# A change to a kernel

A Trainium2 kernel in raw Bass. Each change is traced through the code before it is run; then its result is given, and at the end why.

## The inputs

From the reference program:

~~~python
kernel_name = 'mk_macaron_d1_jaxref_r8_b32a26'
_drawn_inputs = setup_inputs
def setup_inputs(seed: int=0):
    np.random.seed(seed)
    _w = jnp.asarray
    def _L0_attn_setup():
        import jax, jax.numpy as jnp
        import numpy as np
        D_MODEL = 256
        N_HEADS = 16
        HEAD_DIM = D_MODEL // N_HEADS
        ROPE_THETA = 10000.0
        BATCH = 2
        SEQ_LEN = 256
        def _apply_rope(x):
            S = x.shape[2]
            inv_freq = 1.0 / ROPE_THETA ** (jnp.arange(0, HEAD_DIM, 2, dtype=jnp.float32) / HEAD_DIM)
            t = jnp.arange(S, dtype=jnp.float32)
            freqs = jnp.outer(t, inv_freq)
            cos = jnp.cos(freqs)
            sin = jnp.sin(freqs)
            x1 = x[..., 0::2]
            x2 = x[..., 1::2]
            rot = jnp.stack([x1 * cos - x2 * sin, x1 * sin + x2 * cos], axis=-1)
            return rot.reshape(x.shape)
        key = jax.random.key(seed)
        ks = jax.random.split(key, 5)
        scale = 1.0 / np.sqrt(D_MODEL)
        x = jax.random.normal(ks[0], (BATCH, SEQ_LEN, D_MODEL), dtype=jnp.float32)
        Wq = jax.random.normal(ks[1], (D_MODEL, D_MODEL), dtype=jnp.float32) * scale
        Wk = jax.random.normal(ks[2], (D_MODEL, D_MODEL), dtype=jnp.float32) * scale
        Wv = jax.random.normal(ks[3], (D_MODEL, D_MODEL), dtype=jnp.float32) * scale
        Wo = jax.random.normal(ks[4], (D_MODEL, D_MODEL), dtype=jnp.float32) * scale
        return {'x': x, 'Wq': Wq, 'Wk': Wk, 'Wv': Wv, 'Wo': Wo}
    _L0_attn_in = _L0_attn_setup()
    def _L0_ffn_setup():
        import jax, jax.numpy as jnp
        import numpy as np
        EPS = 1e-08
        def _bit_quant(w):
            scale = jnp.maximum(jnp.mean(jnp.abs(w)), EPS)
            w_ternary = jnp.clip(jnp.round(w / scale), -1.0, 1.0)
            return w + jax.lax.stop_gradient(w_ternary - w)
        key = jax.random.key(seed)
        k = jax.random.split(key, 5)
        emb, dff = (256, 1024)
        B, S = (4, 256)
        x = jax.random.normal(k[0], (B, S, emb), dtype=jnp.float32)
        w1 = jax.random.normal(k[1], (dff, emb), dtype=jnp.float32) * 0.02
        b1 = jax.random.normal(k[2], (dff,), dtype=jnp.float32) * 0.02
        w2 = jax.random.normal(k[3], (emb, dff), dtype=jnp.float32) * 0.02
        b2 = jax.random.normal(k[4], (emb,), dtype=jnp.float32) * 0.02
        return {'x': x, 'w1': w1, 'b1': b1, 'w2': w2, 'b2': b2}
    _L0_ffn_in = _L0_ffn_setup()
    _d = {'L0_attn_x': _L0_attn_in['x'], 'L0_attn_Wq': _L0_attn_in['Wq'], 'L0_attn_Wk': _L0_attn_in['Wk'], 'L0_attn_Wv': _L0_attn_in['Wv'], 'L0_attn_Wo': _L0_attn_in['Wo'], 'L0_ffn_w1': _L0_ffn_in['w1'], 'L0_ffn_b1': _L0_ffn_in['b1'], 'L0_ffn_w2': _L0_ffn_in['w2'], 'L0_ffn_b2': _L0_ffn_in['b2']}
    _x0 = _d['L0_attn_x']
    _d['L0_attn_x'] = jax.random.normal(jax.random.fold_in(jax.random.key(seed), 1), (16, 256, 256), dtype=_x0.dtype)
    del _x0
    return _d
def setup_inputs(seed=0):
    import zlib
    import numpy as np
    out = dict(_drawn_inputs(seed))
    spreads = {}
    factors = {'L0_attn_Wq': 8.0,
     'L0_attn_Wk': 8.0,
     'L0_attn_Wv': 8.0,
     'L0_attn_Wo': 8.0,
     'L0_ffn_b1': 8.0,
     'L0_ffn_b2': 200.0}
    for name, (base, spread) in spreads.items():
        noise = np.random.default_rng([zlib.crc32(name.encode()), seed]).standard_normal(out[name].shape)
        drawn = base * np.exp(spread * noise) if base else spread * noise
        out[name] = jnp.asarray(drawn.astype(out[name].dtype))
    for name, factor in factors.items():
        out[name] = (out[name] * factor).astype(out[name].dtype)
    return out
~~~

## The kernel

This version passes the check below. Parts that the changes do not touch are left out, as marked.

~~~python
import concourse.bass as bass
from concourse import mybir
from collections import namedtuple
from contextlib import ExitStack
import numpy as np
F32 = mybir.dt.float32
F32R = mybir.dt.float32r
BF16 = mybir.dt.bfloat16
ALU = mybir.AluOpType
ACT = mybir.ActivationFunctionType
AX = mybir.AxisListType
P = 128
BATCH, SEQ, D, F, HEADS = 16, 256, 256, 1024, 16
HD = D // HEADS
KC = D // P
FC = F // P
# ... lines 17 to 19 left out
CHUNKS = TILES // CT
LAST = CHUNKS - 1
# ... lines 22 to 30 left out
PARTS = 3
# ... lines 32 to 38 left out
def macaron_kernel(nc, x, w1t, b1, w2t, b2, wqk, wv, wo, rope_cos, rope_sin, out):
    ctx = ExitStack()
    with ctx:
        def sb(name, shape, dt=F32):
            return ctx.enter_context(nc.sbuf_tensor(name, shape, dt))
        def bank(name):
            return ctx.enter_context(nc.psum_tensor(name, [P, 512], F32))
        def sem(name):
            return ctx.enter_context(nc.semaphore(name))
# ... lines 48 to 53 stand in the diff
        b1c = sb("b1c", [P, FC])
        b2h = sb("b2h", [P, D])
        wqk_hi, wqk_lo = sb("wqk_hi", [P, KC, 2 * D], F32R), sb("wqk_lo", [P, KC, 2 * D], F32R)
        wv_hi, wv_lo = sb("wv_hi", [P, KC, D], F32R), sb("wv_lo", [P, KC, D], F32R)
        wo_hi, wo_lo = sb("wo_hi", [P, KC, D], F32R), sb("wo_lo", [P, KC, D], F32R)
        cos_t = sb("cos_t", [P, SEQ])
        sin_t = sb("sin_t", [P, 2, SEQ])
        ident = sb("ident", [P, P])
        ident_b = sb("ident_b", [P, P], BF16)
        mask_qk = sb("mask_qk", [P, P], BF16)
        mask_kq = sb("mask_kq", [P, P], BF16)
        ones_mean = sb("ones_mean", [P, P])
        att_t = [sb(f"att_t{n}", [P, KC, SEQ], F32R) for n in ("_hi", "_lo")]
# ... lines 67 to 80 left out
        w1_in, w2_in = [sem(f"w1_in{k}") for k in range(KC)], sem("w2_in")
        bias_in, attw_in, x_in = sem("bias_in"), sem("attw_in"), sem("x_in")
        const_ready, b2_ready = sem("const_ready"), sem("b2_ready")
        attw_hi, attw_lo = sem("attw_hi"), sem("attw_lo")
        s_fold, s_fold2, s_tot, s_mean, s_thr, s_low1, s_low, s_quant = (sem(n) for n in (
            "w1_fold", "w2_fold", "w_tot", "w_mean", "w_thr", "w1_low", "w2_low", "w_quant"))
        ln_stat, ln_mom, ln_rstd, xn_ready = (sem(n) for n in (
            "ln_stat", "ln_mom", "ln_rstd", "xn_ready"))
        xt_ps, xt_hi_s, xt_lo_s = sem("xt_ps"), sem("xt_hi_s"), sem("xt_lo_s")
        h_ready, g_ready, ghi_s, ghi_act, glo_s = sem("h_ready"), sem("g_ready"), sem("ghi_s"), sem("ghi_act"), sem("glo_s")
        y_ready, y_done, xb_ready = sem("y_ready"), sem("y_done"), sem("xb_ready")
        out_s, wo_done = sem("out_s"), sem("att_wo_done")
        by_cos, by_sin, rot, rest = (sb(n, [P, 2, 2 * SEQ]) for n in ("by_cos", "by_sin", "rot", "rest"))
        few = by_cos[0:PARTS, 0, :].bitcast(BF16)
        fence_q, fence_k, minus_rows = (few[:, i * SEQ:(i + 1) * SEQ] for i in range(3))
# ... lines 96 to 101 stand in the diff
        def normaliser(pool, step, done, n, tiles):
            t = slice(0, tiles)
# ... lines 104 to 107 left out
            pool.tensor_tensor(apart[:, t], apart[:, t], apart[:, t], ALU.mult).then_inc(step, 1)
            pool.tensor_scalar(variance[:, t], both[:, t, 1], 4.0 / D, 4.0 * LN_EPS, ALU.mult, ALU.add).then_inc(step, 1)
# ... lines 110 to 119 left out
        def ln_stats(c):
            for t in range(CT):
                nc.vector.bn_stats(stats[:, t, :], res[:, CT * c + t, :]).then_inc(ln_stat, 1)
        def ln_apply(dve, c, n):
            dve.wait_ge(ln_rstd, 2 * n + 2)
            for t in range(CT):
                nc.vector.tensor_scalar(xn[:, t, :], res[:, CT * c + t, :], mean[:, t:t + 1], rstd[:, t:t + 1],
                                        ALU.subtract, ALU.mult).then_inc(xn_ready, 1)
        def transpose_x(pe, n):
            pe.wait_ge(xn_ready, CT * n + CT)
            pe.wait_ge(xt_lo_s, KC * n)
# ... lines 131 to 134 left out
        def round_xt(act, n, hi=xt_hi):
            for k in range(KC):
                act.wait_ge(xt_ps, KC * n + k + 1)
# ... lines 138 to 143 left out
        def hidden(c, f, to, x=(xt_hi, xt_lo)):
# ... lines 145 to 178 left out
        def feed_forward(phase):
# ... lines 180 to 183 left out
            with ExitStack() as stack:
                def sb(name, shape, dt=F32):
                    return stack.enter_context(nc.sbuf_tensor(name, shape, dt))
                if phase == 0:
                    g, g_hi, g_lo = sb("g0", [P, FC, CN]), sb("g_hi0", [P, FC, CN], F32R), sb("g_lo0", [P, FC, CN], F32R)
                    last_hi, last_lo = (sb(n, [P, KC, CN], F32R) for n in ("xt_last_hi", "xt_last_lo"))
                    w1f, w2f = sb("w1f", [P, KC, F]), sb("w2f", [P, FC, D])
                    wqk_f, wv_f, wo_f = sb("wqk_f", [P, KC, 2 * D]), sb("wv_f", [P, KC, D]), sb("wo_f", [P, KC, D])
                    b2f = sb("b2f", [P, D])
                    raw = [w1f[:].rearrange("p c f -> p (c f)"), w2f[:].rearrange("p c f -> p (c f)")]
                    tern = [w1q[:].rearrange("p c f -> p (c f)"), w2q[:].rearrange("p c f -> p (c f)")]
# ... lines 195 to 201 stand in the diff
                    nc.scalar.activation(g[:, f, :], of[:], ACT.Gelu, bias=b1c[:, f:f + 1]).then_inc(g_ready, 1)
                def cast_by_act(act, gc, f):
                    act.wait_ge(g_ready, 4 + FC * gc + f + 1)
                    nc.scalar.copy(g_hi[:, f, :], g[:, f, :]).then_inc(ghi_act, 1)
                def cast_by_dve(dve, gc, f):
                    dve.wait_ge(g_ready, 4 + FC * gc + f + 1)
# ... lines 208 to 218 left out
                def threshold(m):
                    nc.vector.wait_ge(s_mean, m + 1)
                    nc.vector.tensor_scalar(thr[:, m, 0:1], y_bank[m][:, 0:1], QUANT_EPS, 0.5, ALU.max, ALU.mult).then_inc(s_thr, 1)
                    nc.vector.wait_ge(s_thr, 2 * m + 1)
                    nc.vector.tensor_scalar(thr[:, m, 1:2], thr[:, m, 0:1], -1.0, None, ALU.mult).then_inc(s_thr, 1)
# ... lines 224 to 286 left out
                def vector(dve, of_last=None):
                    if phase == 0:
# ... lines 289 to 299 left out
                        for half in range(2):
# ... lines 301 to 304 left out
                            dve.wait_ge(s_low1, half + 1)
# ... lines 306 to 321 left out
                    def turn_first():
                        for rows in rows_in:
                            dve.wait_ge(rows, 48)
                        for t in range(2):
                            dve.wait_ge(turning.qk_ready, t + 1)
                            rope_products(nc, turning, banks[t], t, cos_t, sin_t).then_inc(turning.rope_s, 1)
                        for t in range(2):
                            dve.wait_ge(turning.top_s, t + 1)
                            nc.vector.tensor_tensor(rest[:, t, :], rot[:, t, :], parts[0][:, t, 0, :], ALU.subtract)\
                                .then_inc(turning.rest_s, 1)
                    def chunk(c, following, ahead, begun=0):
                        gc, n = c + base, c + norm + 1
# ... lines 334 to 340 stand in the diff
                        for f in range(FC):
                            if first and f < 2:
                                ternary_w2(f)
                            if closing and f == FC // 2 + 1:
                                split_xt(dve, n)
                            if f in BY_DVE and not first and f >= begun:
                                cast_by_dve(dve, gc, f)
                            if f > begun:
# ... lines 349 to 374 stand in the diff
                    if phase == 0:
                        dve.wait_ge(x_in, 32)
                        ln_stats(1)
                        chunk(0, 1, 2)
                        with dve.Fori(1, LAST - 1) as c:
                            chunk(c, c + 1, c + 2)
                        chunk(LAST - 1, LAST, 0)
# ... lines 382 to 389 stand in the diff
                    dve.wait_ge(y_done, CT * (base + CHUNKS) + 2)
                def scalar(act, of_last=None):
                    if phase == 0:
                        act.preload_act_table(ACT.Gelu)
                        act.sem_inc(g_ready, 4)
                        with nc.allow_non_contiguous_dma(reason="b1 is 4 KiB in all"):
                            act.dma_start(b1c[:], b1.rearrange("(c p) -> p c", p=P)).then_inc(bias_in, 16)
                        act.dma_start(b2f[:], b2.partition_broadcast(P)).then_inc(bias_in, 16)
                    def chunk(c, more, to=xt_hi, begun=0):
                        gc = c + base
                        first = phase == 0 and isinstance(c, int) and c == 0
                        closing = phase == 0 and isinstance(c, int) and c == LAST
                        of = from_zero if begun else in_turn
                        for f in range(begun, FC):
                            gelu(act, gc, f, of[f])
                            if first and f > 0 or f - 1 in BY_ACT and f > begun:
                                cast_by_act(act, gc, f - 1)
                            if closing and f == FC // 2 - 1:
                                round_xt(act, c + norm + 1)
                        if first or FC - 1 in BY_ACT:
                            cast_by_act(act, gc, FC - 1)
                        if closing:
                            for t in range(2):
                                act.wait_ge(turning.rot_s, t + 1)
                                nc.scalar.copy(parts[0][:, t, 0, :], rot[:, t, :]).then_inc(turning.top_s, 1)
                            for t in range(2):
# ... lines 416 to 421 stand in the diff
                        act.wait_ge(w2_in, 32)
                        for k in range(4):
# ... lines 424 to 427 left out
                    if phase == 0:
                        chunk(0, True)
                        act.wait_ge(attw_in, 80)
                        for hi, _, full, _ in att_weights:
                            nc.scalar.copy(hi[:], full[:]).then_inc(attw_hi, 1)
                        with act.Fori(1, LAST - 1) as c:
                            chunk(c, True)
# ... lines 435 to 442 stand in the diff
                    def mean_of(m):
                        pe.wait_ge(s_tot, m + 1)
                        nc.tensor.matmul(y_bank[m][:, 0:1], ones_mean[:], wtot[:, m:m + 1], start=True, stop=True)\
                          .then_inc(s_mean, 1)
                    def first_qk(n):
                        pe.wait_ge(xt_hi_s, KC * n + KC)
                        pe.wait_ge(xt_lo_s, KC * n + KC)
                        for t in range(2):
                            qk_products(nc, banks[t], t, (wqk_hi, wqk_lo), [part[:, :, 0:SEQ] for part in (xt_hi, xt_lo)])\
                                .then_inc(turning.qk_ready, 1)
                    def chunk(c, more):
# ... lines 454 to 456 left out
                        opening = phase == 1 and isinstance(c, int) and c == 0
                        into = from_zero if opening else in_turn
                        closing = phase == 0 and isinstance(c, int) and c == LAST
                        pe.wait_ge(xt_hi_s, KC * n + KC)
                        pe.wait_ge(xt_lo_s, KC * n + KC)
                        for f in range(FC):
                            if closing and f == FC // 2:
                                transpose_x(pe, n + 1)
                            if f == 2 and first:
                                mean_of(1)
                            if f == FC // 2 and first:
# ... lines 468 to 475 stand in the diff
                                pe.wait_ge(g_ready, FC * gc + f + 1)
                            hidden(gc, f, into[f], (last_hi, last_lo) if closing else (xt_hi, xt_lo))
                        def second(t, f):
                            to = (y_bank + h_bank if closing else y_bank + y_bank)[t]
# ... lines 480 to 482 left out
                            if f == FC - 1:
                                last.then_inc(y_ready, 1)
                        if first:
                            pe.wait_ge(s_quant, 3)
                        if closing:
# ... lines 488 to 494 stand in the diff
                            pe.wait_ge(glo_s, FC * gc + f + 1)
                            for t in range(2):
# ... lines 497 to 502 stand in the diff
                            else:
                                pe.wait_ge(y_done, CT * gc + t + 1)
                            for f in range(FC):
                                second(t, f)
                    if phase == 0:
                        pe.wait_ge(const_ready, 14)
                        mean_of(0)
                        transpose_x(pe, 0)
                        pe.wait_ge(s_quant, 1)
# ... lines 512 to 524 stand in the diff
        after = feed_forward(1)
        block = ctx.enter_context(nc.Block())
# ... lines 527 to 547 left out
        def _(pe):
            before.tensor(pe)
            attend.tensor(pe)
            after.tensor(pe, attend.helpers)
Q_RUNS = ((0, 0, 2), (2, 0, 3), (5, 0, 1))
K_RUNS = ((0, 0, 3), (3, 0, 1), (4, 0, 2))
STORES = 16 * len(Q_RUNS)
# ... lines 555 to 561 stand in the diff
        self.p, self.known = p, pairs is None
        self.par = p % 2 if self.known else par
        self.pairs = pairs
    def has(self, n, least=0, most=BATCH - 1):
        return not self.known or least <= self.p + n <= most
    def parity(self, n):
        return (self.par + n) % 2
    def turn(self, n):
        return (self.p + n) // 2 if self.known else self.pairs + (self.par + n) // 2
def periods(loop, step):
# ... lines 572 to 575 left out
    with loop(0, times) as i:
        for k in range(2):
            p = start + k
            for h in range(2):
                step(Period(2 * i + p, p % 2, i + p // 2), h)
    for p in range(start + 2 * times, AFTER):
        for h in range(2):
# ... lines 583 to 589 stand in the diff
        for n, (i, a, k) in enumerate(PASSES):
            last = nc.tensor.matmul(to[:, e * SEQ:(e + 1) * SEQ], w[i][:, k, (2 * t + e) * P:(2 * t + e + 1) * P],
                                    x[a][:, k, :], start=n == 0, stop=n == len(PASSES) - 1)
    return last
def rope_products(nc, turning, bank, t, cos_t, sin_t):
# ... lines 595 to 597 left out
    for e in range(2):
        last = nc.vector.tensor_tensor(turning.by_sin[:, t, e * SEQ:(e + 1) * SEQ], q[:, 1 - e, :], sin_t[:, e, :], ALU.mult)
    return last
def store_turned(sp, turning, b, par, t, runs):
    for slot, part, n in runs:
# ... lines 603 to 609 stand in the diff
    s_ring, t_ring, o_bank, mixed = banks[0:3], banks[3:5], banks[5], banks[6:8]
    mt_bank = s_ring[2]
# ... lines 612 to 620 stand in the diff
    with ExitStack() as ctx:
        def sb(name, shape, dt=F32):
            return ctx.enter_context(nc.sbuf_tensor(name, shape, dt))
# ... lines 624 to 631 stand in the diff
        m_parts = sb("m_parts", [P, QT, P // HALF, HALF], BF16)
# ... lines 633 to 676 stand in the diff
        def sync(sp):
            def load(p, h):
                b, par = p.p + 2, p.parity(2)
                if p.has(0):
                    sp.wait_ge(t_ready, UNITS * p.p + 6 * h + 6)
                heads = slice(HALF * h, HALF * h + HALF)
# ... lines 683 to 688 left out
            def store(p, t, runs):
                b, par = p.p + 3, p.parity(3)
                sp.wait_ge(low_s, 2 * b + t + 1)
                store_turned(sp, turning, b, par, t, runs)
            def max_rows(p, h):
# ... lines 694 to 724 stand in the diff
                if p.has(1):
# ... lines 726 to 729 left out
            for t, runs in enumerate((Q_RUNS, K_RUNS)):
# ... lines 731 to 736 stand in the diff
                pool.wait_ge(v_done, b + 1)
                if p.has(-1):
                    pool.wait_ge(pv_done, 2 * p.p)
                pool.tensor_copy(v_pad[par][:, :, :, 0:HD],
                                 v_all[:, bass.ts(b, QT), :].rearrange("p t (h e) -> p t h e", e=HD)).then_inc(vp_ready, 1)
            def split_max(p, h):
                n = 2 * (p.p + 1) + h
                pool.wait_ge(s_done, UNITS * (p.p + 1) + 6 * h + 6)
                if p.has(0) or h:
                    pool.wait_ge(mt_ps, n)
                pool.tensor_tensor(m_parts[:, :, 0, :], mx[:, h, :, :], zero[:], ALU.add).then_inc(max_s, 1)
                pool.wait_ge(max_s, 4 * n + 1)
                pool.tensor_tensor(max_rest[:], mx[:, h, :, :], m_parts[:, :, 0, :], ALU.subtract).then_inc(max_s, 1)
                pool.wait_ge(max_s, 4 * n + 2)
                pool.tensor_tensor(m_parts[:, :, 1, :], max_rest[:], zero[:], ALU.add).then_inc(max_s, 1)
                pool.wait_ge(max_s, 4 * n + 3)
                pool.tensor_tensor(m_parts[:, :, 2, :], max_rest[:], m_parts[:, :, 1, :], ALU.subtract).then_inc(max_s, 1)
            def rotate(p, t):
# ... lines 755 to 758 left out
                pool.tensor_tensor(rot[:, t, :], by_cos[:, t, :], by_sin[:, t, :], ALU.add).then_inc(rot_s, 1)
            def low(p, t):
                b, par = p.p + 3, p.parity(3)
                pool.wait_ge(mid_s, 2 * b + t + 1)
                pool.tensor_tensor(parts[par][:, t, 2, :], rest[:, t, :], parts[par][:, t, 1, :], ALU.subtract).then_inc(low_s, 1)
# ... lines 764 to 767 left out
            def step(p, h):
                opening = p.known and p.p == FIRST
# ... lines 770 to 797 left out
        def vector(dve, then):
            def maxima(p, h, units=range(6)):
                b = p.p + 1
                for n in (6 * h + i for i in units):
                    g, u = n // 3, n % 3
                    dve.wait_ge(s_ready, UNITS * b + n + 1)
                    if n == 6 * h and p.has(0):
                        dve.wait_ge(max_s, 4 * (2 * (b - 1) + h) + 2)
# ... lines 806 to 811 left out
                    nc.vector.tensor_reduce(o, i, AX.X, ALU.max).then_inc(s_done, 1)
            def statistics(pair):
                for t in range(CT):
                    nc.vector.bn_stats(stats[:, t, :], res[:, CT * pair + t, :]).then_inc(stat_s, 1)
            def normalise(p):
# ... lines 817 to 820 left out
                for t in range(QT):
                    n = QT * par + t
                    nc.vector.tensor_scalar(xn[:, n, :], res[:, QT * b + t, :], mean[:, n:n + 1], rstd[:, n:n + 1],
                                            ALU.subtract, ALU.mult).then_inc(xn_s, 1)
            def rope(p):
                b = p.p + 3
                for t in range(2):
# ... lines 828 to 830 left out
                    rope_products(nc, turning, mixed[t], t, cos_t, sin_t).then_inc(rope_s, 1)
            def take_rest(p, t):
                b, par = p.p + 3, p.parity(3)
                dve.wait_ge(top_s, 2 * b + t + 1)
# ... lines 835 to 843 stand in the diff
                nc.vector.tensor_tensor(lo, mixed[0][:].rearrange("p (k n) -> p k n", k=KC), hi.bitcast(F32), ALU.subtract)\
                  .then_inc(xt_lo_s, 1)
            def step(p, h):
                opening = p.known and p.p == FIRST
                last = p.known and p.p == BATCH
# ... lines 849 to 856 stand in the diff
                    if p.has(4, 2):
                        normalise(p)
                    if p.known and p.p == BATCH - 2:
                        dve.wait_ge(wo_done, 3)
# ... lines 861 to 865 left out
                    if p.known and p.p == BATCH - 1:
                        ln_stats(1)
                    if p.has(3) and not opening:
                        rope(p)
                    if p.known and p.p == BATCH - 2:
# ... lines 871 to 880 stand in the diff
                    if p.par == 1 and p.has(5, 2, BATCH - 2) and not opening:
                        statistics(p.turn(5))
                    if last:
# ... lines 884 to 897 stand in the diff
            dve.sem_inc(wo_done, 1)
# ... lines 899 to 910 stand in the diff
                    if n == 6 * h and (p.has(-1) or h):
                        act.wait_ge(pv_done, 2 * p.p + h)
                    act.wait_ge(t_ready, UNITS * p.p + n + 1)
                    nc.scalar.activation(probs[g % 2][:, 512 * u:512 * u + 512], t_ring[n % 2][:], ACT.Exp, scale=0.25)\
                      .then_inc(t_done, 1)
            def top(p, t):
# ... lines 917 to 920 left out
                nc.scalar.copy(parts[par][:, t, 0, :], rot[:, t, :]).then_inc(top_s, 1)
            def middle(p, t):
                b, par = p.p + 3, p.parity(3)
                act.wait_ge(rest_s, 2 * b + t + 1)
                nc.scalar.copy(parts[par][:, t, 1, :], rest[:, t, :]).then_inc(mid_s, 1)
            def copy_v(p, of=mixed[1]):
                b = p.p + 3
                act.wait_ge(v_ready, b + 1)
                nc.scalar.copy(v_all[:, bass.ts(b, QT), :].rearrange("p t d -> p (t d)"), of[:]).then_inc(v_done, 1)
            def copy_xt(p):
                act.wait_ge(xt_ps, p.p + 3)
                nc.scalar.copy(xt[p.parity(4)][0], mixed[0][:].rearrange("p (k n) -> p k n", k=KC)).then_inc(xt_hi_s, 1)
            def copy_max(p, h):
# ... lines 934 to 938 left out
                nc.scalar.copy(mt[h][:], mt_bank[0:PARTS * HALF, 0:SEQ // 2].bitcast(BF16)).then_inc(mt_sb, 1)
            def step(p, h):
# ... lines 941 to 948 left out
                    exponentials(p, 0)
# ... lines 950 to 956 stand in the diff
                    if p.has(3):
# ... lines 958 to 977 left out
        def tensor(pe):
# ... lines 979 to 987 left out
            def S(p, n):
                b, par, g, u = p.p + 1, p.parity(1), n // 3, n % 3
                if n == 0 and not p.has(-1):
                    pe.wait_ge(rows_in[par], 48)
# ... lines 992 to 1010 left out
            def T(p, n):
# ... lines 1012 to 1027 left out
                last.then_inc(t_ready, 1)
            def PV(p, h):
                par = p.par
                pe.wait_ge(t_done, UNITS * p.p + 6 * h + 6)
                if h == 0:
                    pe.wait_ge(vp_ready, p.p + 1)
                if p.has(-1) or h:
                    pe.wait_ge(o_copied, 2 * p.p + h)
# ... lines 1036 to 1044 left out
                last.then_inc(pv_done, 1)
            def MT(p, h):
                pe.wait_ge(max_s, 4 * (2 * (p.p + 1) + h) + 4)
                for t in range(QT):
                    last = nc.tensor.transpose(mt_bank[:, t * P // 2:(t + 1) * P // 2].bitcast(BF16),
                                               m_parts[:, t, :, :].rearrange("p a h -> p (a h)"), ident_b[:])
                last.then_inc(mt_ps, 1)
            def QK(p):
                b, par = p.p + 3, p.parity(3)
# ... lines 1054 to 1061 stand in the diff
            def V(p, to=mixed[1]):
                b, par = p.p + 3, p.parity(3)
# ... lines 1064 to 1078 left out
            def step(p, h):
# ... lines 1080 to 1088 left out
                if h == 0:
                    if closing:
                        hidden_ahead(pe, 1)
                    if last:
                        pe.wait_ge(t_done, UNITS * BATCH)
# ... lines 1094 to 1101 left out
                else:
# ... lines 1103 to 1106 left out
                    if closing:
                        pe.wait_ge(mt_sb, 2 * BATCH)
                        hidden_ahead(pe, 2)
# ... lines 1110 to 1117 stand in the diff
                        transpose_x(pe, following)
                if p.has(1):
                    MT(p, h)
# ... lines 1121 to 1130 stand in the diff
    nc = bacc.Bacc("TRN2", target_bir_lowering=False, num_devices=1)
    freq = (1.0 / np.float32(10000.0) ** (np.arange(0, HD, 2, dtype=np.float32) / np.float32(HD))).astype(np.float32)
# ... lines 1133 to 1154 left out
~~~

## The check

Each version is built for the chip and then run in the instruction-level simulator with its race detector on. The run must end, and the outputs must be finite and agree with the reference within bounds. A version can fail by a data race, a semaphore race, a deadlock, NaN or inf, wrong values, a read of memory that it has not written, or a refusal by the build. The simulator fills memory that was never written with NaN and refuses most reads of bytes that still belong to an earlier tile. The race detector takes semaphore waits and drains, with what follows from them, as order. Queue order serves between TensorE's matmuls and transposes, except in the row-tile case below; on another engine it does not order a compute instruction's write after an earlier compute instruction's read, whatever the distance. It also counts as data races, when nothing orders them, two engines on one PSUM bank and 32-partition quadrant, reads included; two matmuls from different row tiles of one tiling mode into one bank and quadrant; and two Pool instructions in which different Q7 cores both read or both write the same 16 partitions, the cores being counted from each operand's start partition. A wait on an engine's compute instruction covers its earlier compute instructions. Most reads of SBUF or PSUM bytes last written under another tensor's name are refused, padding included.

## Change 1, to the kernel above

~~~diff
--- before.py
+++ after.py
@@ -48,6 +48,7 @@
         banks = [bank(f"bank{i}") for i in range(8)]
         scratch = nc.dram_tensor("qk_slots", (BATCH, 2, SLOTS, 2, HD // 2, HEADS, SEQ), BF16, kind="Internal").ap()
         rden_dram = nc.dram_tensor("rden_slots", (BATCH, 2, 4 * KC * SEQ), F32, kind="Internal").ap()
+        heads_dram = nc.dram_tensor("head_slots", (BATCH, 2, 4, 2 * HD, KC * SEQ), F32, kind="Internal").ap()
         res = sb("res", [P, TILES, D])
         w1q = sb("w1q", [P, KC, F], F32R)
         w2q = sb("w2q", [P, FC, D], F32R)
@@ -96,6 +97,7 @@
         rows_in = [sem(f"att_rows_in{p}") for p in range(2)]
         parts = [sb(f"parts{p}", [P, 2, PARTS, 2 * SEQ], BF16) for p in range(2)]
         den, rden = (sb(n, [P, 2, KC * SEQ * 4 // P]) for n in ("den", "rden"))
+        o_sb, att, rden_rows = (sb(n, [P, KC * SEQ]) for n in ("o_sb", "att", "rden_rows"))
         turning = Turning(scratch, by_cos, by_sin, rot, rest, parts,
                           *(sem("qkv_" + n) for n in ("qk_ready", "rope", "rot", "top", "rest", "mid", "low")),
                           [[sem(f"qkv_{t}_stored{p}") for t in "qk"] for p in range(2)])
@@ -195,7 +197,7 @@
                     att_weights = ((wqk_hi, wqk_lo, wqk_f, wqk), (wv_hi, wv_lo, wv_f, wv), (wo_hi, wo_lo, wo_f, wo))
                 else:
                     g_lo = sb("g_lo1", [P, FC, CN], F32R)
-                    sb("not_used1", [P, 10 * F // 4, 4])
+                    sb("not_used1", [P, 10 * F // 4 - 64, 4])
                     g, g_hi = sb("g1", [P, FC, CN]), sb("g_hi1", [P, FC, CN], F32R)
                 def gelu(act, gc, f, of):
                     act.wait_ge(h_ready, FC * gc + f + 1)
@@ -334,7 +336,7 @@
                         first = phase == 0 and isinstance(c, int) and c == 0
                         closing = phase == 0 and isinstance(c, int) and c == LAST
                         before = phase == 0 and isinstance(c, int) and c == LAST - 1
-                        opening = phase == 1 and isinstance(c, int) and c == 0
+                        late = phase == 1 and isinstance(c, int) and c < 2
                         y = y_bank + h_bank if closing else y_bank + y_bank
                         if closing:
                             ln_apply(dve, following, n)
@@ -349,26 +351,30 @@
                                 if first and f in (2, 3):
                                     ternary_w2(f)
                                 low_part(dve, gc, f - 1, first)
+                            if late and c == 0 and f == FC - 3:
+                                of_last.reciprocals(dve)
+                        if late:
+                            of_last.normed_heads(dve, c)
                         low_part(dve, gc, FC - 1, first)
                         if closing:
                             turn_first()
                         elif following is not None:
                             ln_apply(dve, following, n)
                         dve.wait_ge(xb_ready, gc + 1)
-                        if opening:
-                            of_last.normed_heads(dve)
+                        if late:
+                            of_last.low_att(dve, c)
                         for t in range(CT):
                             if t == 2 and following is not None and not closing:
                                 if before:
                                     split_xt(dve, n, last_hi, last_lo)
                                 else:
                                     split_xt(dve, n)
-                                if opening:
-                                    of_last.low_att(dve)
                                 if ahead is not None:
                                     if phase == 0 and not before:
                                         dve.wait_ge(x_in, 16 * c + 48)
                                     ln_stats(ahead)
+                                if late:
+                                    of_last.add_output(dve, c)
                             dve.wait_ge(y_ready, CT * gc + t + 1)
                             nc.vector.scalar_tensor_tensor(res[:, CT * c + t, :], y[t][:, 0:D], 0.5,
                                                            res[:, CT * c + t, :], ALU.mult, ALU.add).then_inc(y_done, 1)
@@ -382,8 +388,8 @@
                         chunk(LAST, 0, None)
                     else:
                         chunk(0, 1, 2, BEGUN)
-                        of_last.add_output(dve)
-                        with dve.Fori(1, LAST - 1) as c:
+                        chunk(1, 2, 3)
+                        with dve.Fori(2, LAST - 1) as c:
                             chunk(c, c + 1, c + 2)
                         chunk(LAST - 1, LAST, None)
                         chunk(LAST, None, None)
@@ -416,6 +422,8 @@
                                 act.wait_ge(turning.rest_s, t + 1)
                                 nc.scalar.copy(parts[0][:, t, 1, :], rest[:, t, :]).then_inc(turning.mid_s, 1)
                         elif more:
+                            if phase == 1 and isinstance(c, int) and c < 2:
+                                of_last.copy_att(act, c)
                             round_xt(act, c + norm + 1, to)
                     if phase == 0:
                         round_xt(act, 0)
@@ -435,8 +443,8 @@
                         chunk(LAST - 1, True, last_hi)
                     else:
                         chunk(0, True, begun=BEGUN)
-                        of_last.copy_att(act)
-                        with act.Fori(1, LAST) as c:
+                        chunk(1, True)
+                        with act.Fori(2, LAST) as c:
                             chunk(c, True)
                     chunk(LAST, phase == 0)
                 def tensor(pe, of_last=None):
@@ -468,8 +476,8 @@
                                 pe.wait_ge(s_quant, 2)
                             if opening and f < AHEAD:
                                 continue
-                            if phase == 1 and into[f] is banks[5]:
-                                pe.wait_ge(wo_done, BATCH + 1)
+                            if phase == 1 and not opening and f == 3:
+                                pe.wait_ge(wo_done, BATCH + (0 if isinstance(c, int) and c == 1 else 1))
                             if opening:
                                 pe.wait_ge(g_ready, 4 + FC * gc + f - 4)
                             else:
@@ -488,7 +496,7 @@
                             first_qk(n + 1)
                         pe.wait_ge(y_done, CT * gc + 2)
                         if opening:
-                            pe.wait_ge(wo_done, BATCH)
+                            pe.wait_ge(wo_done, BATCH - 1)
                         for f in range(FC):
                             if first:
                                 pe.wait_ge(s_quant, 3 + f // 2)
@@ -497,6 +505,8 @@
                                 second(t, f)
                         if more and not closing:
                             transpose_x(pe, n + 1)
+                        if phase == 1 and isinstance(c, int) and c < 2:
+                            of_last.output(pe, c)
                         for t in range(2, CT):
                             if closing:
                                 pe.wait_ge(g_ready, 4 + FC * gc + FC // 2 + t - 1)
@@ -512,13 +522,13 @@
                         chunk(0, True)
                     else:
                         chunk(0, True)
-                        of_last.output(pe)
-                    with pe.Fori(1, LAST) as c:
+                        chunk(1, True)
+                    with pe.Fori(1 + phase, LAST) as c:
                         chunk(c, True)
                     chunk(LAST, phase == 0)
                 return Stage(sync, gpsimd, vector, scalar, tensor, helpers)
         before = feed_forward(0)
-        attend = attention(nc, sem, banks, turning, res, (wqk_hi, wqk_lo), (wv_hi, wv_lo), (wo_hi, wo_lo), cos_t, sin_t, ident, ident_b, mask_qk, mask_kq, att_t, den, rden, rden_dram, rows_in, minus_rows,
+        attend = attention(nc, sem, banks, turning, res, (wqk_hi, wqk_lo), (wv_hi, wv_lo), (wo_hi, wo_lo), cos_t, sin_t, ident, ident_b, mask_qk, mask_kq, att_t, o_sb, att, rden_rows, den, rden, rden_dram, heads_dram, rows_in, minus_rows,
                            fence_q, fence_k, pad_cols, stats, normaliser, mean, rstd, xn, xt_hi, xt_lo,
                            CHUNKS + 1, moments, ln_stats, ln_apply, transpose_x, round_xt, split_xt, hidden_ahead,
                            staging_free, y_ready, y_done, wo_done)
@@ -555,7 +565,7 @@
 LOADS = 16 * 2
 UNITS = 3 * GROUPS
 HALF = HEADS // 2
-FIRST, LOOPED, AFTER = -2, (1, 5), 17
+FIRST, LOOPED, AFTER = -2, (3, 4), 17
 PASSES = tuple((w, a, k) for w, a in ((0, 0), (0, 1), (1, 0)) for k in range(KC))
 class Period:
     def __init__(self, p, par=None, pairs=None):
@@ -583,7 +593,7 @@
             step(Period(p), h)
 Helpers = namedtuple("Helpers", "gelu cast_by_act cast_by_dve low_part")
 Stage = namedtuple("Stage", "sync gpsimd vector scalar tensor helpers")
-LastOutput = namedtuple("LastOutput", "normed_heads copy_att low_att output add_output")
+LastOutput = namedtuple("LastOutput", "reciprocals normed_heads copy_att low_att output add_output")
 Turning = namedtuple("Turning", "scratch by_cos by_sin rot rest parts qk_ready rope_s rot_s top_s rest_s mid_s low_s stored")
 def qk_products(nc, to, t, w, x):
     for e in range(2):
@@ -603,7 +613,7 @@
         sp.dma_start(turning.scratch[b, t, slot:slot + n].rearrange("a e d h s -> (d h) (a e) s"),
                      turning.parts[par][:, t, part:part + n, :].rearrange("p j (e s) -> p (j e) s", e=2))\
           .then_inc(turning.stored[par][t], 16)
-def attention(nc, sem, banks, turning, res, wqk, wv, wo, cos_t, sin_t, ident, ident_b, mask_qk, mask_kq, att_t, den, rden, rden_dram, rows_in, minus_rows,
+def attention(nc, sem, banks, turning, res, wqk, wv, wo, cos_t, sin_t, ident, ident_b, mask_qk, mask_kq, att_t, o_sb, att, rden_rows, den, rden, rden_dram, heads_dram, rows_in, minus_rows,
               fence_q, fence_k, pad_cols, stats, normaliser, mean, rstd, xn, xt_hi, xt_lo,
               following, moments, ln_stats, ln_apply, transpose_x, round_xt, split_xt, hidden_ahead,
               staging_free, y_ready, y_done, wo_done):
@@ -612,9 +622,9 @@
     scratch, by_cos, by_sin, rot, rest, parts, qk_ready, rope_s, rot_s, top_s, rest_s, mid_s, low_s, stored = turning
     stat_s, mom_s, rstd_s, xn_s, xt_ps, xt_hi_s, xt_lo_s, v_ready, v_done = (sem("qkv_" + n) for n in (
         "stat", "mom", "rstd", "xn", "xt_ps", "xt_hi", "xt_lo", "v_ready", "v_done"))
-    (s_ready, s_done, max_s, t_ready, t_done, pv_done, o_copied, heads_in, den_in, den_s, rden_out, rden_in, normed, att_hi_s,
+    (s_ready, s_done, max_s, t_ready, t_done, pv_done, o_copied, o_stored, heads_in, den_in, den_s, rden_out, rden_in, normed, att_hi_s,
      att_lo_s, wo_ready, mt_ps, mt_sb, vp_ready, zeroed) = (sem("att_" + n) for n in (
-        "s_ready", "s_done", "max", "t_ready", "t_done", "pv_done", "o_copied", "heads_in", "den_in", "den", "rden_out", "rden_in",
+        "s_ready", "s_done", "max", "t_ready", "t_done", "pv_done", "o_copied", "o_stored", "heads_in", "den_in", "den", "rden_out", "rden_in",
         "normed", "att_hi", "att_lo", "wo_ready", "mt_ps", "mt_sb", "vp_ready", "zeroed"))
     loaded = [[sem(f"att_loaded{p}{h}") for h in range(2)] for p in range(2)]
     m_loaded = [[sem(f"att_m_loaded{p}{h}") for h in range(2)] for p in range(2)]
@@ -624,8 +634,6 @@
         v_all = sb("v_all", [P, TILES, D])
         v_pad = [sb(f"v_pad{p}", [P, QT, HEADS, 32]) for p in range(2)]
         probs = [sb(f"probs{p}", [P, 4 * SEQ + 4 * P]) for p in range(2)]
-        o_all = sb("o_sb", [P, KC * SEQ])
-        att_all, rden_all = sb("att", [P, KC * SEQ]), sb("rden_rows", [P, KC * SEQ])
         q6, k6 = zip(*([sb(f"{n}6_{p}", [ROWS, HEADS, SEQ], BF16) for n in "qk"] for p in range(2)))
         mx = sb("mx", [P, 2, QT, HALF])
         max_rest = sb("max_rest", [P, QT, HALF])
@@ -633,44 +641,42 @@
         zero = sb("zero", [P, QT, HALF])
         mt = [sb(f"mt{h}", [PARTS * HALF, SEQ], BF16) for h in range(2)]
         xt = [[part[:, :, k * SEQ:(k + 1) * SEQ] for part in (xt_hi, xt_lo)] for k in range(2)]
-        def closes(p, n):
-            return p.known and p.p + n == BATCH - 1
-        def o_sb(p, n):
-            return by_cos[:, 0, :] if closes(p, n) else o_all[:]
-        def att(p, n):
-            return rot[:, 0, :] if closes(p, n) else att_all[:]
-        def rden_rows(p, n):
-            return rot[:, 1, :] if closes(p, n) else rden_all[:]
         def constant_rows(queue, par):
             queue.dma_start(k6[par][SCORED:ROWS, :, :], minus_rows.unsqueeze(1).broadcast_to([PARTS, HEADS, SEQ]))\
                  .then_inc(rows_in[par], 16)
             for buf, rows in ((q6, fence_q), (k6, fence_k)):
                 queue.dma_start(buf[par][0:FENCE, :, :], rows.unsqueeze(1).broadcast_to([FENCE, HEADS, SEQ])).then_inc(rows_in[par], 16)
+        def reciprocals(dve, p):
+            dve.wait_ge(den_in, 32 * p.p)
+            if p.has(-2):
+                dve.wait_ge(rden_out, 16 * (p.p - 1))
+            nc.vector.reciprocal(rden[:], den[:]).then_inc(den_s, 1)
         def normed_heads(dve, p):
-            dve.wait_ge(heads_in, 128 * p.p)
-            dve.wait_ge(rden_in, 16 * p.p)
-            o = att(p, -1)
-            nc.vector.tensor_tensor(o, o, rden_rows(p, -1), ALU.mult).then_inc(normed, 1)
+            dve.wait_ge(heads_in, 16 * (p.p - 1))
+            dve.wait_ge(rden_in, 16 * (p.p - 1))
+            nc.vector.tensor_tensor(att[:], att[:], rden_rows[:], ALU.mult).then_inc(normed, 1)
         def copy_att(act, p):
-            act.wait_ge(normed, p.p)
-            nc.scalar.copy(att_t[0][:].rearrange("p k s -> p (k s)"), att(p, -1)).then_inc(att_hi_s, 1)
+            act.wait_ge(normed, p.p - 1)
+            nc.scalar.copy(att_t[0][:].rearrange("p k s -> p (k s)"), att[:]).then_inc(att_hi_s, 1)
         def low_att(dve, p):
-            dve.wait_ge(att_hi_s, p.p)
-            nc.vector.tensor_tensor(att_t[1][:].rearrange("p k s -> p (k s)"), att(p, -1),
+            dve.wait_ge(att_hi_s, p.p - 1)
+            nc.vector.tensor_tensor(att_t[1][:].rearrange("p k s -> p (k s)"), att[:],
                                     att_t[0][:].rearrange("p k s -> p (k s)").bitcast(F32), ALU.subtract).then_inc(att_lo_s, 1)
         def output(pe, p, to=mixed[1]):
-            pe.wait_ge(att_lo_s, p.p)
-            if p.has(3):
+            pe.wait_ge(att_lo_s, p.p - 1)
+            if to is o_bank:
+                pe.wait_ge(o_copied, 2 * BATCH)
+            elif p.has(3):
                 pe.wait_ge(v_done, p.p + 4)
-            elif p.has(-2):
-                pe.wait_ge(wo_done, p.p)
+            else:
+                pe.wait_ge(wo_done, p.p - 1)
             for t in range(QT):
                 for n, (w, a, k) in enumerate(PASSES):
                     last = nc.tensor.matmul(to[:, t * D:(t + 1) * D], att_t[a][:, k, t * P:(t + 1) * P], wo[w][:, k, :],
                                             start=n == 0, stop=n == len(PASSES) - 1)
             last.then_inc(wo_ready, 1)
         def add_output(dve, p, of=mixed[1]):
-            b = p.p - 1
+            b = p.p - 2
             dve.wait_ge(wo_ready, b + 1)
             nc.vector.tensor_tensor(res[:, bass.ts(b, QT), :], of[:].rearrange("p (t d) -> p t d", t=QT),
                                     res[:, bass.ts(b, QT), :], ALU.add).then_inc(wo_done, 1)
@@ -694,31 +700,36 @@
                 par = p.parity(1)
                 sp.wait_ge(mt_sb, 2 * (p.p + 1) + h + 1)
                 sp.dma_start(q6[par][SCORED:ROWS, HALF * h:HALF * h + HALF, :], mt[h][:]).then_inc(m_loaded[par][h], 16)
-            def heads(p, h):
-                n, half = -1 if h == 0 else 0, (h + 1) % 2
+            def store_heads(p, h):
                 sp.wait_ge(o_copied, 2 * p.p + h)
-                if half == 0 and p.has(-1) and not closes(p, n):
-                    sp.wait_ge(att_lo_s, p.p)
-                if half == 0 and p.has(-1) and closes(p, n):
-                    sp.wait_ge(den_s, p.p)
-                of, to = o_sb(p, n), att(p, n)
-                sp.dma_start(den[:, half, :], of[HD:P:32, :]).then_inc(den_in, 16)
-                for j in range(4):
-                    row = (4 * half + j) * HD
-                    sp.dma_start(to[row:row + HD, :], of[32 * j:32 * j + HD, :]).then_inc(heads_in, 16)
-            def reciprocal_rows(p):
+                sp.dma_start(heads_dram[p.p - 1 + h, 1 - h].rearrange("j r s -> (j r) s"), o_sb[:]).then_inc(o_stored, 16)
+            def load_den(p):
+                sp.wait_ge(o_stored, 32 * p.p)
+                for half in range(2):
+                    sp.dma_start(den[:, half, :], heads_dram[p.p - 1, half, :, HD, :]).then_inc(den_in, 16)
+            def store_rden(p):
                 sp.wait_ge(den_s, p.p)
                 sp.dma_start(rden_dram[p.p - 1].rearrange("h (p c) -> p h c", p=P), rden[:]).then_inc(rden_out, 16)
-                sp.wait_ge(rden_out, 16 * p.p)
-                sp.dma_start(rden_rows(p, -1), rden_dram[p.p - 1].rearrange("h (j s) -> h j s", j=4).unsqueeze(2)
+            def load_output(p):
+                b = p.p - 2
+                if p.known and p.p > BATCH:
+                    sp.wait_ge(att_lo_s, p.p - 2)
+                    sp.wait_ge(rden_out, 16 * (p.p - 1))
+                sp.dma_start(att[:], heads_dram[b, :, :, 0:HD, :]).then_inc(heads_in, 16)
+                sp.dma_start(rden_rows[:], rden_dram[b].rearrange("h (j s) -> h j s", j=4).unsqueeze(2)
                              .broadcast_to([2, 4, HD, KC * SEQ])).then_inc(rden_in, 16)
             def step(p, h):
                 if p.has(-1) if h == 0 else p.has(0):
-                    heads(p, h)
-                if h == 0 and p.has(-1):
-                    reciprocal_rows(p)
+                    store_heads(p, h)
+                if h == 0 and p.has(-2):
+                    load_output(p)
                 if p.has(2):
                     load(p, h)
+                if p.has(-1):
+                    if h == 0:
+                        load_den(p)
+                    else:
+                        store_rden(p)
                 if h == 1 and p.has(3):
                     store(p, 0, Q_RUNS)
                     store(p, 1, K_RUNS)
@@ -731,6 +742,7 @@
                 sp.wait_ge(low_s, t + 1)
                 store_turned(sp, turning, 0, 0, t, runs)
             periods(sp.Fori, step)
+            load_output(Period(BATCH + 1))
         def gpsimd(pool):
             def pad(p):
                 b, par = p.p + 1, p.parity(1)
@@ -835,9 +847,6 @@
                 if p.has(2):
                     dve.wait_ge(low_s, 2 * (b - 1) + t + 1)
                 nc.vector.tensor_tensor(rest[:, t, :], rot[:, t, :], parts[par][:, t, 0, :], ALU.subtract).then_inc(rest_s, 1)
-            def reciprocals(p):
-                dve.wait_ge(den_in, 32 * p.p)
-                nc.vector.reciprocal(rden[:], den[:]).then_inc(den_s, 1)
             def low_xt(p):
                 hi, lo = xt[p.parity(4)]
                 dve.wait_ge(xt_hi_s, p.p + 3)
@@ -849,8 +858,6 @@
                 if h == 0:
                     if p.has(1):
                         maxima(p, 0)
-                    if p.has(-1) and not last:
-                        reciprocals(p)
                     if opening:
                         statistics(p.turn(5))
                         rope(p)
@@ -871,10 +878,12 @@
                         ln_apply(dve, 0, following)
                 else:
                     if p.has(-1) and not last:
+                        reciprocals(dve, p)
+                    if p.has(-2) and not last:
                         normed_heads(dve, p)
                     if p.has(1):
                         maxima(p, 1, range(3))
-                    if p.has(-1) and not last:
+                    if p.has(-2) and not last:
                         low_att(dve, p)
                     if p.has(1):
                         maxima(p, 1, range(3, 6))
@@ -884,14 +893,12 @@
                         then.cast_by_dve(dve, CHUNKS, 3)
                         then.low_part(dve, CHUNKS, 2)
                         then.low_part(dve, CHUNKS, 3)
-                        reciprocals(p)
-                        add_output(dve, Period(BATCH - 1))
                     if p.has(3):
                         take_rest(p, 0)
                         take_rest(p, 1)
                     if p.has(4, 2):
                         low_xt(p)
-                    if p.has(-1, 0, BATCH - 3):
+                    if p.has(-2) and not last:
                         add_output(dve, p)
                     if p.known and p.p == BATCH - 2:
                         split_xt(dve, following)
@@ -899,12 +906,12 @@
             periods(dve.Fori, step)
         def scalar(act, then):
             def copy_heads(p, h):
-                n = -1 if h == 0 else 0
                 act.wait_ge(pv_done, 2 * p.p + h)
                 if p.has(-1):
-                    act.wait_ge(heads_in, 64 * (2 * p.p + h - 1))
-                    act.wait_ge(den_in, 16 * (2 * p.p + h - 1))
-                nc.scalar.copy(o_sb(p, n), o_bank[:]).then_inc(o_copied, 1)
+                    act.wait_ge(o_stored, 16 * (2 * p.p + h - 1))
+                if h == 0 and p.has(-2):
+                    act.wait_ge(rden_out, 16 * (p.p - 1))
+                nc.scalar.copy(o_sb[:], o_bank[:]).then_inc(o_copied, 1)
             def exponentials(p, h, units=range(6)):
                 for n in (6 * h + i for i in units):
                     g, u = n // 3, n % 3
@@ -950,7 +957,7 @@
                 if h == 1:
                     if p.has(0):
                         exponentials(p, 1, range(3))
-                    if p.has(-1) and not last:
+                    if p.has(-2) and not last:
                         copy_att(act, p)
                     if p.has(0):
                         exponentials(p, 1, range(3, 6))
@@ -1054,8 +1061,8 @@
                 for t in range(2):
                     if t == 0 and p.has(3, 2):
                         pe.wait_ge(xt_lo_s, b - 1)
-                    if t == 1 and p.has(-2):
-                        pe.wait_ge(wo_done, p.p)
+                    if t == 1 and p.has(-3):
+                        pe.wait_ge(wo_done, p.p - 1)
                     elif t == 1 and p.has(2, 1):
                         pe.wait_ge(v_done, b)
                     qk_products(nc, mixed[t], t, wqk, xt[par]).then_inc(qk_ready, 1)
@@ -1110,8 +1117,7 @@
                     if last:
                         hidden_ahead(pe, 5)
                         hidden_ahead(pe, 6)
-                        output(pe, Period(BATCH - 1))
-                    if p.has(-1, 0, BATCH - 3):
+                    if p.has(-2) and not last:
                         output(pe, p)
                     if p.known and p.p == BATCH - 2:
                         pe.wait_ge(s_done, UNITS * BATCH)
@@ -1121,10 +1127,11 @@
                 if p.has(0):
                     PV(p, h)
             periods(pe.Fori, step)
-        end = Period(BATCH)
         return Stage(sync, gpsimd, vector, scalar, tensor, LastOutput(
-            lambda dve: normed_heads(dve, end), lambda act: copy_att(act, end), lambda dve: low_att(dve, end),
-            lambda pe: output(pe, end, o_bank), lambda dve: add_output(dve, end, o_bank)))
+            lambda dve: reciprocals(dve, Period(BATCH)),
+            lambda dve, c: normed_heads(dve, Period(BATCH + c)), lambda act, c: copy_att(act, Period(BATCH + c)),
+            lambda dve, c: low_att(dve, Period(BATCH + c)), lambda pe, c: output(pe, Period(BATCH + c), o_bank),
+            lambda dve, c: add_output(dve, Period(BATCH + c), o_bank)))
 def kernel(**inputs):
     import concourse.bacc as bacc
     from concourse.bass_utils import run_bass_kernel_spmd
~~~

### Trace

1. Hunks in order.
- `heads_dram` is a new DRAM tensor [16,2,4,32,512].
- `o_sb`, `att` and `rden_rows` become outer tensors of 2 KiB each, so the `rot`/`by_cos` variants for the last batch go.
- `not_used1` shrinks by 64*16 = 1024 bytes.
- The phase 1 DVE, ACT and PE chunks 0 and 1 take over the outputs of batches 14 and 15 through `o_bank`. The loops start at 2.
- The waits on `wo_done` are renumbered.
- `LOOPED` becomes (3, 4), which loops periods 3..10.
- Head rows go o_sb → DRAM → `att`/`den`. Output for batch b moves to period b+2.
- `o_stored` is a new semaphore.
- `reciprocals` moves to half 1, `add_output(15)` to period 15, and QK's wait to `wo_done >= p-1`.

2. Shapes. `heads_dram[b, half]` flattens to [128,512], the same as `o_sb`. `[b,:,:,0:HD,:]` holds 2*4*16*512 elements, which is `att`'s 128*512. `[b,half,:,HD,:]` is 4*512 = 2048, and `den[:, half, :]` is 128*16 = 2048. Row 32j+HD is the denominator, as in the old `of[HD:P:32, :]`. Half 1 of batch p-1 is stored at h=0 and half 0 of batch p at h=1, as before.

3. `o_sb` has one slot. Copies are numbered 1 at (0,1), 2 at (1,0), and 2p+h in general. The copy waits `o_stored >= 16*(2p+h-1)`, the previous store. The store waits `o_copied >= 2p+h`. Each store is alone on its semaphore, so partial DMA increments cannot mislead a wait.

4. `den`. `load_den(p)` waits `o_stored >= 32p`, which covers both halves of batch p-1. `reciprocals(p)` waits `den_in >= 32p`. Can `load_den(p)` overwrite `den` early? On SP, `store_rden(p-1)` has already waited `den_s >= p-1`. `rden` is rewritten only after `rden_out >= 16*(p-1)`. Both close.

5. `load_output(p)` for p ≤ 16 has no printed wait of its own, so two orders need proof.
- It reads `rden_dram[p-2]`. `store_heads(p,0)` waits `o_copied >= 2p`, and that ACT copy waited `rden_out >= 16*(p-1)`, the store of batch p-2.
- It overwrites `att` and `rden_rows`, last read by `copy_att(p-1)`, `low_att(p-1)` and `normed_heads(p-1)`. The same copy waited `pv_done >= 2p`. PV(p-1,1) stands on PE after `output(p-1)`, which waited `att_lo_s >= p-2`, the count after `low_att(p-1)`. For p=3 that is 1, from period 2. For p=16 it is 14, from period 15.
- The head rows of batch p-2 were stored before `load_den(p-1)` passed.

6. Counts. `heads_in` at period 2 is 16 = 16*(p-1), and the 16th load, p=17, gives 256. `normed`, `att_hi_s`, `att_lo_s` and `wo_ready` are all p-1 after period p. `wo_done` starts at 1, so it is p after `add_output(p)`. QK(p) needs the add of p-1, hence p-1, guarded by `has(-3)`. Periods 1 and 2 take the `v_done >= b` branch. `output(2)` waits `v_done >= 6`, which is V(2), batch 5. `output(13)` waits `wo_done >= 12`, the add of period 12.

7. Looped periods 3..10. `has` is always true there. The strictest cases are `has(-3)` at 3 (batch 0), `has(4, 2)` at 10 (14), and `has(5, 2, BATCH-2)` at odd 9 (14). Start 3 gives par 1 and pairs i+1, and turn(5) = i+4 = (2i+8)//2. These hold.

8. Is there a cycle? ACT's copy (p,0) needs `rden_out` of p-1. That needs DVE's reciprocal at (p-1,1), which needs SP's `load_den(p-1)` at (p-1,0) after `t_ready` for six units. PE gets those with the exponentials of (p-1,0). No later item is required.

9. Ending. `reciprocals(Period(16))` runs in chunk 0 at f=5 and waits `den_in >= 512`, which is supplied at SP (16,0). `store_rden(16)` then passes. `load_output(17)` waits `att_lo_s >= 15`, given by chunk 0's `low_att`, and `rden_out >= 256`. DVE asks for `heads_in >= 256` only in chunk 1. SP therefore advances.

10. Chunk 0 on three engines. DVE does `normed_heads` and the last low part, then `ln_apply`, then `low_att`. ACT does `copy_att` after its gelus and before `round_xt`. PE issues the products of t=0,1, the transposes, then `output` before t=2. DVE waits `wo_ready >= 15` inside t == 2, after the split. PE reaches `output` without needing that point, so no cycle arises.

11. `att_t` in chunk 1. Can ACT's `copy_att(1)` overwrite what PE's output(16) reads? ACT waits `normed >= 16`, and DVE issued that after `add_output` had waited `wo_ready >= 15`. The DVE `low_att` follows the same wait. This is ordered.

12. Bank 5. Output(16) waits `o_copied >= 32`, so ACT has read the last heads. Output(17) has no direct `wo_done` wait, but chunk 1 at f == 3 waited `wo_done >= 16`. From chunk 2 the value is 17. Gelu reads of bank 5 precede, since PE waited `glo_s` for every f. The mapping of `in_turn` is left out. `first_qk` writes banks 0 and 1 after the transposes are read, and period 14's transposes wait `s_done`, which suggests transposes in the score ring, h banks 2..5, and f=3 as bank 5's first use. If transposes used bank 5, the earlier `low_att` would expose them, but PV occupies bank 5 at period 14, which argues against it.

13. Bank 7. `output(15)` now runs in (15,1) after `wo_done >= 14`, and no QK or V exists at 15. The opening's products wait `wo_done >= 15`, its add. The targets of `hidden_ahead` are left out.

14. SBUF overlay, bytes from the stage base. Attention has v_all to 32768, v_pad to 40960, probs to 53248, q6_0 to 61440, k6_0 to 69632, q6_1 to 77824, k6_1 to 86016 and small tensors to 87808. Phase 1 has g at 56320..72704 and g_hi at 72704..89088. So g_hi[0] now lies in q6_1, where formerly it lay in k6_0, and g_hi[6..7] cover mx and mt. Batch 15's T reads q6_1. A cast needs gelu(0) on ACT. The exponentials wait for `t_ready` of all T, so gelus placed after them are ordered; that placement is left out. mx and mt die in period 14 through the mt_ps, mt_sb and m_loaded chain, ahead of g_hi[6].

15. Space. The stage peak was 92160+1792 = 93952 and is now 89088, with 6144 added outside, a net of +1280. The printed outer tensors with the new ones, plus xn and xt at their evident sizes, give about 122.9 KB. With 89088 this is near 212.0 KB against about 208 KiB. Lines 67 to 80 are left out, so the total cannot be closed. The 1024-byte trim matches a deliberate fit.

16. Residual batches 14 and 15 belong to chunk 7. Its `ln_stats` runs in chunk 5, after the adds of chunks 0 and 1 on DVE.

17. Weighing. No printed line yields a fault. The riskiest new access is the waitless reload of `att` and `rden_rows` in `load_output`, closed by `act.wait_ge(rden_out, 16 * (p.p - 1))` and the `pv_done` chain. The residual risks are the overlay of g_hi[0] on q6_1 (a race) and the tight space (a refusal). The forecast is a pass.

Verdict before the run: it passes the check (chance of passing: 77 in 100).

### Result

The version failed with a data race.

~~~text
RaceCondition: Single-core race (core 0)
WRITE(xt_last_lo) without proper synchronization with prior op WRITE(q6_0) that updates att_rows_in0 to 32, but this WRITE only waited on att_rows_in0 >= 0. The prior op is SDMA packets on HWDGE queue of SP (qSPDynamicHW) engines 0,1,2 (#18 on engine 0).
Prior Instruction I-95 :  SP DMACopy out=[dt.bfloat16@q6_0_set:[[4096, 3], [256, 16], [1, 256]]] in=[dt.bfloat16@by_cos_set:[[2048, 3], [0, 16], [1, 256]]] queue=qSPDynamicHW mode=Copy oob_is_err=True cce_op=AluOpType.bypass single_packet=False ant_dge_precooked=False  update:S[att_rows_in0]+=16
Current Instruction I-1643 : DVE TensorTensor wait:S[xt_hi_s]>=15 out=[dt.float32r@xt_last_lo_set:[[1024, 128], [1, 512]]] in=[dt.float32@bank0_set:[[512, 128], [1, 512]], dt.float32@xt_last_hi_set:[[1024, 128], [1, 512]]] op=AluOpType.subtract  update:S[xt_lo_s]++1
~~~

## Trying a fix

The message: a DVE write of `xt_last_lo`, waiting only on `xt_hi_s`, is unordered after SP's fence-row DMA into `q6_0`. Phase 0 puts `xt_last_lo` at stage bytes 53248..57344, after three 16384-byte g tensors and `xt_last_hi`. Attention's `v_all`, `v_pad` and `probs` end at 53248. The removed `o_all`, `att_all` and `rden_all` kept `q6_0` at 59392, in dead staging; removing them lowered it to 53248, where the preloaded constants hit `xt_last_lo`. Moving the 32768 bytes of q6/k6 above 57344 gives a stage of 90112; with the printed outer tensors, `xn` and `xt` (122912) that passes the limit of about 212,800. So `constant_rows` must wait for the last phase 0 hidden product, the last reader: `h_ready >= FC * CHUNKS`. `turn_first` already waits for these rows before overwriting their source.

~~~diff
--- before.py
+++ after.py
@@ -532,5 +532,5 @@
                            fence_q, fence_k, pad_cols, stats, normaliser, mean, rstd, xn, xt_hi, xt_lo,
                            CHUNKS + 1, moments, ln_stats, ln_apply, transpose_x, round_xt, split_xt, hidden_ahead,
-                           staging_free, y_ready, y_done, wo_done)
+                           staging_free, y_ready, y_done, wo_done, h_ready)
         after = feed_forward(1)
         block = ctx.enter_context(nc.Block())
@@ -617,5 +617,5 @@
               fence_q, fence_k, pad_cols, stats, normaliser, mean, rstd, xn, xt_hi, xt_lo,
               following, moments, ln_stats, ln_apply, transpose_x, round_xt, split_xt, hidden_ahead,
-              staging_free, y_ready, y_done, wo_done):
+               staging_free, y_ready, y_done, wo_done, h_ready):
     s_ring, t_ring, o_bank, mixed = banks[0:3], banks[3:5], banks[5], banks[6:8]
     mt_bank = s_ring[2]
@@ -643,4 +643,5 @@
         xt = [[part[:, :, k * SEQ:(k + 1) * SEQ] for part in (xt_hi, xt_lo)] for k in range(2)]
         def constant_rows(queue, par):
+            queue.wait_ge(h_ready, FC * CHUNKS)
             queue.dma_start(k6[par][SCORED:ROWS, :, :], minus_rows.unsqueeze(1).broadcast_to([PARTS, HEADS, SEQ]))\
                  .then_inc(rows_in[par], 16)
~~~

PE consumes `xt_last_lo` before the 64th `h_ready`, and PE waited for the DVE write, so the row DMAs follow both. PE's hidden products need nothing from `turn_first`, so no cycle shows; a left-out caller placed before work that phase 0 needs would deadlock. No byte is added. The main risk is a second overlay fault that this one hid, such as `g_hi[0]` on `q6_1` while batch 15 is still read. Chance of passing: 66 in 100.

The patched version passed the check.

The run confirms that waiting for the last phase 0 hidden product closes the race; the patched version was not run on a chip. It cures the fault but over-orders: `k6_0`, `q6_1` and `k6_1` miss `xt_last_lo`, yet wait too. It gives up preloading the rows during phase 0's products; the wait could stand before the `q6_0` copy alone, if that copy were issued after the other row copies on its queue; as printed, the `k6` fence copy follows it and would wait too. The 122912 total rests on left-out `xn` and `xt` sizes, and no run tested that padding would not fit.

## Why change 1 failed

The deciding rule is the check's: a DMA write is ordered against an engine's access to the same bytes only through semaphore waits and drains, with what follows from them. Before the change, `q6_0` and `xt_last_lo` shared no bytes, so these lines needed no wait between them: the printed `dve.wait_ge(rows, 48)` stands in `turn_first`, one chunk after `split_xt(dve, n, last_hi, last_lo)`.

A chip would likely be harmed too (not run). If the DMA lands first, DVE destroys fence rows on partitions 0 to 2, and no printed line rewrites them. If it lands after DVE's write and before PE's last read, it corrupts the operand of the last chunk's `hidden`.

The trace in hindsight. Step 14 went wrong. It counts `q6_0` to 61440, that is from 53248, but compares `attention` only with phase 1 and never with the phase 0 stage. Step 17's "No printed line yields a fault" is therefore too strong: the printed allocations give the shared bytes, and no printed wait orders the two writes. The calls of `constant_rows` are left out, so it is the message that shows that no left-out wait does so either. That `turn_first` waits for the `constant_rows` DMAs shows that `q6` is filled while phase 0 still runs.

The same step's suspicion, `g_hi[0]` inside `q6_1`, was sound to leave open. The patched version moves no tensor, so that overlap is still there, and its run reported no race on it. Step 15's net growth of 1280 bytes recounts correctly, and the simulator runs show that the build accepted it.

To carry over. When a change adds, removes, resizes or reorders tensors in a scope whose addresses are shared with other stages, recompute the offset of every later tensor against each overlapping stage, the earlier one included. Check any buffer filled by an early DMA first.
